# A change to a kernel

A Trainium2 kernel in raw Bass for eight cores. Each change is traced through the code before it is run; then its result is given, and at the end why.

## The inputs

From the reference program:

~~~python
kernel_name = 'mk_recurrent_d1_jaxref_1024_4e6351'
~~~

The reference program's inputs, by name, type and shape, before any split over the cores:

~~~text
L0_attn_x: float32 [2, 8192, 1024]
L0_attn_Wq: float32 [1024, 1024]
L0_attn_bq: float32 [1024]
L0_attn_Wk: float32 [1024, 1024]
L0_attn_bk: float32 [1024]
L0_attn_Wv: float32 [1024, 1024]
L0_attn_bv: float32 [1024]
L0_attn_Wo: float32 [1024, 1024]
L0_attn_bo: float32 [1024]
L0_ffn_W_fc: float32 [4096, 1024]
L0_ffn_ln_w: float32 [4096]
L0_ffn_ln_b: float32 [4096]
L0_ffn_W_proj: float32 [1024, 4096]
~~~

## The kernel

This version passes the check below. Parts that the changes do not touch are left out, as marked.

~~~python
import numpy as np
from contextlib import ExitStack
import ml_dtypes
import concourse.bass as bass
import concourse.mybir as mybir
F32 = mybir.dt.float32
BF16 = mybir.dt.bfloat16
AF = mybir.ActivationFunctionType
ALU = mybir.AluOpType
AXX = mybir.AxisListType.X
D = 1024
HP = 8
FF = 4096
HCN = FF // 128
SEQ = 8192
NG = SEQ // 512
OWN = SEQ // 4
LN_EPS = 1e-5
ABS_EPS = 1e-6
def build():
    nc = bass.Bass("TRN2", target_bir_lowering=False)
    def inp(name, shape, dt=F32):
        return nc.dram_tensor(name, shape, dt, kind="ExternalInput").ap()
# ... lines 24 to 34 left out
    lnw_i = inp("lnw", [128, HCN])
    lnb_i = inp("lnb", [128, HCN])
    tabk = inp("tabk", [NG, 128, 4096], BF16)
    tabq = inp("tabq", [4, 128, 4096], BF16)
    ind_i = inp("ind", [128, 1024], BF16)
    mask_i = inp("mask", [128, 512], BF16)
    y = nc.dram_tensor("y", [OWN, D], F32, kind="ExternalOutput").ap()
    K_dram = nc.dram_tensor("K_dram", [HP, 128, SEQ], BF16).ap()
    V_dram = nc.dram_tensor("V_dram", [HP, 128, 64 * 192], BF16).ap()
    xn_dram = nc.dram_tensor("xn_dram", [4, 128, 4096], BF16).ap()
    z_dram = nc.dram_tensor("z_dram", [HCN, 128, OWN], F32).ap()
    wp_dram = nc.dram_tensor("wp_dram", [HCN, 128, D], BF16).ap()
    es = ExitStack()
    def sb(name, shape, dt=F32):
        return es.enter_context(nc.sbuf_tensor(name, shape, dt))
    S = nc.alloc_semaphore
    identb = sb("identb", [128, 128], BF16)
    ones_f = sb("ones_f", [128, 128])
    epscol = sb("epscol", [128, 1])
    ones_b = sb("ones_b", [128, 128], BF16)
    masks = sb("masks", [128, 512], BF16)
    bqc = sb("bqc", [128, 8])
    bkc = sb("bkc", [128, 8])
    bvc = sb("bvc", [128, 8])
    lnwc = sb("lnwc", [128, HCN])
    lnbc = sb("lnbc", [128, HCN])
    uacc = sb("uacc", [16, 4])
    udiag = sb("udiag", [16, 16])
    bias8 = sb("bias8", [128, 8])
    gsum = sb("gsum", [128, 64])
    gs2 = sb("gs2", [128, 2])
    thr = sb("thr", [128, 4])
    Q_sb = sb("Q_sb", [128, HP * OWN], BF16)
    psS = [es.enter_context(nc.psum_tensor(f"psS{i}", [128, 1024], F32)) for i in range(2)]
    pb = [es.enter_context(nc.psum_tensor(f"pb{i}", [128, 512], F32)) for i in range(4)]
    esA = ExitStack()
    sbA = lambda name, shape, dt=F32: esA.enter_context(nc.sbuf_tensor(name, shape, dt))
    ind_s = sbA("ind_s", [128, 1024], BF16)
    sq = [sbA(f"sq{i}", [128, 1024], BF16) for i in range(2)]
    kr = [sbA(f"kr{i}", [128, 1024], BF16) for i in range(2)]
    kab = [sbA(f"kab{i}", [128, 1024], BF16) for i in range(2)]
# ... lines 76 to 95 left out
    acc1 = esW.enter_context(nc.sbuf_tensor("acc1", [128, D], F32))
    acc0 = esW.enter_context(nc.sbuf_tensor("acc0", [128, D], F32))
    zb = [esW.enter_context(nc.sbuf_tensor(f"zb{i}", [128, D], F32)) for i in range(3)]
    wo_sb = esW.enter_context(nc.sbuf_tensor("wo_sb", [128, 8 * D], BF16))
    esB = ExitStack()
    sbB = lambda name, shape, dt=F32: esB.enter_context(nc.sbuf_tensor(name, shape, dt))
    xn5 = sbB("xn5", [128, 4 * 4096], BF16)
    wfc = [sbB(f"wfc{i}", [128, D], BF16) for i in range(3)]
    zst = [sbB(f"zst{i}", [128, 512]) for i in range(4)]
    wfb = [sbB(f"wfb{i}", [128, D]) for i in range(3)]
    ta = sbB("ta", [128, D], BF16)
    tb = sbB("tb", [128, D], BF16)
    wpo = [sbB(f"wpo{i}", [128, D], BF16) for i in range(2)]
    Ksb = sbB("Ksb", [128, SEQ], BF16)
    Vsb = sbB("Vsb", [128, 64 * 192], BF16)
    Pb = [sbB(f"Pb{i}", [128, 1024], BF16) for i in range(5)]
    rs = [sbB(f"rs{i}", [128, 512]) for i in range(2)]
    cx = [sbB(f"cx{i}", [128, 512]) for i in range(2)]
    ey = [sbB(f"ey{i}", [128, 512]) for i in range(2)]
    esB.close()
    esD = ExitStack()
    sbD = lambda name, shape, dt=F32: esD.enter_context(nc.sbuf_tensor(name, shape, dt))
    wpp = sbD("wpp", [128, HCN * D], BF16)
    hT = [sbD(f"hT{i}", [128, HCN * 256], BF16) for i in range(2)]
    t1 = [sbD(f"t1{i}", [128, 512]) for i in range(2)]
    hsq = [sbD(f"hsq{i}", [128, D], BF16) for i in range(2)]
    hs = sbD("hs", [128, D])
    hs1 = sbD("hs1", [128, 256])
    hq1 = sbD("hq1", [128, 256])
    xf = [sbD(f"xf{i}", [128, D]) for i in range(2)]
    out = [sbD(f"out{i}", [128, D]) for i in range(2)]
    meanc = sbD("meanc", [128, 16])
    negmu = sbD("negmu", [128, 16])
    varc = sbD("varc", [128, 16])
    rstdc = sbD("rstdc", [128, 16])
    bob = sbD("bob", [128, D])
    esD.close()
    esW.close()
    s_const = S("const_by_gpsimd")
    q_const = S("q_const")
    q_c0 = S("q_const_of_projections")
    q_wk = [S(f"q_wk{i}") for i in range(4)]
    q_wv = S("q_wv")
    q_wq = S("q_wq")
    q_x = [S(f"q_x{i}") for i in range(4)]
    s_bst = S("bn_stats_done")
    s_mv = S("mean_var_done")
    s_lnv = S("ln_of_var")
# ... lines 144 to 173 left out
    s_r1 = S("pv_first_rounds")
    s_pv = S("pv")
    s_ue = S("unit_copied")
    s_sh = S("unit_halves_shifted")
    s_nr = S("unit_norm_steps")
    q_wf = [S(f"q_wf{i}") for i in range(3)]
    s_tn = S("ternary_steps")
    s_tern = S("ternary_done")
    q_wp = [S("q_wp0"), S("q_wp1")]
    q_xt = S("q_xt")
    s_fl = S("fc_low_half_done")
    s_f = S("fc_done")
    s_zc = S("fc_copied")
    q_z = [S(f"q_z{i}") for i in range(4)]
    q_w2 = S("q_w2")
    q_wo = S("q_wo")
    q_bo = S("q_bo")
    q_zb = [S(f"q_zb{i}") for i in range(3)]
    s_gelu = S("gelu_done")
    s_hsq = S("h_squared")
    s_ha = S("h_added")
    s_hqa = S("h2_summed")
    s_hr = S("h_sums_folded")
    s_cp = S("c_rows_pe")
    s_cc = S("c_rows_copied")
    s_st = S("h_stats_pe")
    s_sd = S("h_stats_dve")
    s_sa = S("h_stats_act")
    q_f = [S("q_f0"), S("q_f1")]
    s_pj = S("proj_done")
    s_t = S("t_steps")
    s_si = S("silu_done")
    s_wo = S("wo_done")
    s_o = S("out_steps")
    q_y = [S("q_y0"), S("q_y1")]
    KU = lambda g, p: 4 * g + 4 * (g // 4) + p
    QU = lambda s, p: 20 * s + 16 + p
    NU = 80
    NST = [16 * s + 10 for s in range(4)]
    UNITS = [(q, s) for q in range(8) for s in range(4)]
    G0 = [0]
    for q, s in UNITS:
        G0.append(G0[-1] + NST[s])
    NSTEP = G0[-1]
    def parts_of(s):
        d = 16 * s
        return ([[(kc, 0, 0)] for kc in range(d + 4)] +
                [[(d + 4 + i, 1, 0), (d + 12 + i, 3, 384)] for i in range(4)] +
                [[(d + 8 + i, 2, 0), (d + 9 + i, 2, 256)] for i in (0, 2)])
    STEPS = [(u, q, s, parts) for u, (q, s) in enumerate(UNITS) for parts in parts_of(s)]
    DIAG = [parts[0][0] >= 16 * s for (u, q, s, parts) in STEPS]
    NDIAG = [0]
# ... lines 226 to 231 left out
        at = G + 2 if u == 0 else max(G + 2, G0[u] + 4 + k // 2)
        AV1[at].append(G)
        AV2[at + 1].append(G)
    NB = 4 * HCN
    FILL0 = 64
    FILL = [0]
    hold = FILL0
    for G in range(NSTEP):
        k, n = G - G0[STEPS[G][0]], FILL[-1]
        if G < hold or k < 2 or 4 <= k < 7 or len(STEPS[G][3]) == 2:
            more = 0
        elif k < 4:
            more = 2 * k - 2
        else:
            more = 2 if n % 16 < 8 or n % 8 in (0, 3, 6) else 1
        more = min(more, 8 - n % 8, 8 * (NB + 1) - n)
        FILL.append(n + more)
        if more and (n + more) % 8 == 0:
            hold = G + 2
    assert FILL[-1] == 8 * (NB + 1)
    FDONE = [next(G for G in range(NSTEP) if FILL[G + 1] >= 8 * n + 16) for n in range(NB)]
    CROW_AT = {NSTEP - 50 + 8 * i: i for i in range(4)}
    BLOCKS_AT = {G: [n for n in range(NB) if FDONE[n] == G] for G in set(FDONE)}
    NORM = {}
    at = 0
    for u in range(31):
        at = max(at, G0[u + 1] + 2)
# ... lines 259 to 261 left out
    PREP, ORDER = {}, []
    nf, np_, todo, ends = 0, 0, [], []
    for G in range(NSTEP):
        if DIAG[G] or G in NORM or G < 26:
            continue
        if not todo and len(ends) >= 3 and G < ends[-3] + 10:
            continue
        if not todo:
            if nf < HCN and nf <= np_ + 1 and (nf < 3 or G > FDONE[4 * (nf - 3) + 3] + 1):
                ORDER.append(nf)
                nf += 1
            elif np_ < HCN and np_ < nf:
                ORDER.append(HCN + np_)
                np_ += 1
# ... lines 276 to 279 left out
        if not todo:
            ends.append(G)
    assert len(ORDER) == 64 and not todo
    TILE_AT = [ORDER.index(j) for j in range(64)]
    FREE_AT = {G0[4 * q + 3] + min(16 * r + 15, NST[3] - 1): (q + 1, r) for q in range(7) for r in range(4)}
# ... lines 285 to 288 left out
    def k_banks(g, p):
        return (v0[:], v1[:]) if g in (0, NG - 1) and p % 2 else (kA, kB)
    def v_banks(g, sub):
        return (kA, kB) if g == NG - 1 and sub % 2 else (v0[:], v1[:])
    cA, cB = pb[0], pb[1]
    fps = [pb[2], pb[3]]
    ops = [pb[2][:], pb[3][:], psS[0][:, 0:512], psS[0][:, 512:1024]]
    sqp = [pb[0][:, 0:256], pb[1][:, 0:256]]
    stp = [pb[0][:, 256:260], pb[1][:, 256:260]]
    wop = [psS[1][:, 0:512], psS[1][:, 512:1024]]
    GABS = [range(0)] * 2 + [range(5 * (g - 2), min(5 * (g - 1), 64)) for g in range(2, NG)]
# ... lines 300 to 312 left out
    def attn_over(e):
        e.wait_ge(s_pv, NSTEP)
        e.wait_ge(s_nr, 12 * 32)
    def ffn1_over(e):
        e.wait_ge(s_f, 4 * HCN)
        e.wait_ge(s_zc, 4 * HCN)
        for i in range(4):
            e.wait_ge(q_z[i], 16 * HCN)
    def prep_over(e):
        e.wait_ge(s_tern, 64)
        e.wait_ge(q_wp[0], 16 * 16)
        e.wait_ge(q_wp[1], 16 * 16)
    def sync_program(e):
        def load_x(g, sub):
            if g:
                e.wait_ge(s_xn, 4 * (g - 1) + sub + 1)
            r0 = 512 * g + 128 * sub
            e.dma_start(out=xt[:, sub * D:(sub + 1) * D], in_=x_kv[r0:r0 + 128, :]).then_inc(q_x[sub], 16)
        def load_tab(t):
            s, r = divmod(t, 5)
            if t >= 2:
                e.wait_ge(s_rope, 4 * (t - 1))
            src = tabq[s] if r == 4 else tabk[4 * s + r]
            e.dma_start(out=tab[t % 2][:], in_=src).then_inc(q_tab[t % 2], 16)
        def store_k(g, p):
            n = 4 * g + p
            e.wait_ge(s_rope, KU(g, p) + 1)
            e.dma_start(out=K_dram.rearrange("(r f) p c -> f p r c", f=4)[p][:, :, g * 512:(g + 1) * 512],
                        in_=kr[n % 4][:].rearrange("p (r c) -> p r c", r=2)).then_inc(q_ko[n % 4], 16)
        def store_v(g):
            e.wait_ge(s_vev, 8 * (g + 1))
            e.dma_start(out=V_dram.rearrange("q p (c v) -> p q c v", v=192)[:, :, 4 * g:4 * g + 4, :],
                        in_=Vst[g % 2][:].rearrange("p (q c v) -> p q c v", q=8, c=4)).then_inc(q_vo[g % 2], 16)
# ... lines 346 to 355 left out
        for g in range(NG):
# ... lines 357 to 378 left out
            if g:
                store_v(g)
            if g % 4 == 3 and t + 3 < 20:
                load_tab(t + 3)
        def load_kv(q, r):
            e.dma_start(out=Ksb[:, 2048 * r:2048 * (r + 1)],
                        in_=K_dram[q, :, 2048 * r:2048 * (r + 1)]).then_inc(q_kv[r], 16)
            e.dma_start(out=Vsb[:, 16 * 192 * r:16 * 192 * (r + 1)],
                        in_=V_dram[q, :, 16 * 192 * r:16 * 192 * (r + 1)]).then_inc(q_kv[r], 16)
# ... lines 388 to 402 left out
        for G in range(NSTEP):
            for n in BLOCKS_AT.get(G, []):
                hc, tt = divmod(n, 4)
                e.wait_ge(s_zc, n + 1)
                e.dma_start(out=z_dram[hc, :, tt * 512:(tt + 1) * 512], in_=zst[n % 4][:]).then_inc(q_z[n % 4], 16)
# ... lines 408 to 415 left out
        def load_xf(tc):
            if tc >= 2:
                e.wait_ge(s_o, 8 * (tc - 1))
            e.dma_start(out=xf[tc % 2][:], in_=x_kv[tc * 512:tc * 512 + 128, :]).then_inc(q_f[tc % 2], 16)
# ... lines 420 to 424 left out
            e.wait_ge(s_o, 8 * (tc + 1))
            e.dma_start(out=y[tc * 128:(tc + 1) * 128, :], in_=out[tc % 2][:]).then_inc(q_y[tc % 2], 16)
            if tc + 2 < 16:
                load_xf(tc + 2)
        e.wait_ge(q_y[0], 16 * 8)
        e.wait_ge(q_y[1], 16 * 8)
    def gpsimd_program(e):
        e.memset(identb[:], 0.0).then_inc(s_const, 1)
        e.wait_ge(s_const, 1)
        e.affine_select(out=identb[:], in_=identb[:], compare_op=ALU.not_equal, fill=1.0, base=0,
                        pattern=[[-1, 128]], channel_multiplier=1)
        e.memset(epscol[:], LN_EPS)
        e.memset(uacc[:], 0.0).then_inc(s_const, 1)
        wv = lambda w: w.rearrange("(c p) n -> p c n", p=128)
        wsv = lambda w: w[:].rearrange("p (c n) -> p c n", c=8)
        for p in range(4):
            e.dma_start(out=wsv(Wk_sb)[:, :, 256 * p:256 * (p + 1)],
                        in_=wv(Wk_p)[:, :, 256 * p:256 * (p + 1)]).then_inc(q_wk[p], 16)
        e.dma_start(out=wsv(Wv_sb), in_=wv(Wv)).then_inc(q_wv, 16)
        e.memset(ones_f[:], 1.0)
        e.memset(ones_b[:], 1.0)
        for i in range(2):
            ms = e.memset(Vst[i][:].rearrange("p (c v) -> p c v", v=192)[:, :, 64:128], 1.0)
        ms.then_inc(s_const, 1)
        def load_g(j):
            if j >= 2:
                e.wait_ge(s_gabs, j - 1)
            src = WfT[j] if j < 32 else WpT[j - 32]
            e.dma_start(out=gt[j % 2][:], in_=src).then_inc(q_g[j % 2], 16)
        for g in range(NG):
            s, k = divmod(g, 4)
            e.wait_ge(s_xev, 4 * g + 1)
            if k == 0 and s >= 2:
                e.wait_ge(s_k, QU(s - 2, 3) + 1)
                e.wait_ge(q_xn, 16 * (s - 1))
            e.tensor_copy(out=xo[s % 2][:].rearrange("p (f t) -> p f t", f=8)[:, :, 128 * k:128 * (k + 1)],
                          in_=xnT[g % 2][:].rearrange("p (f t) -> p f t", f=8)[:, :, 0:128]).then_inc(s_xo, 1)
            if k == 3:
                e.wait_ge(s_xo, 4 * (s + 1))
                e.dma_start(out=xn_dram[s], in_=xo[s % 2][:]).then_inc(q_xn, 16)
            if g == 1:
# ... lines 466 to 469 left out
        def load_w(n):
            j = ORDER[n]
            src = WfT[j] if j < HCN else WpT[j - HCN]
            e.dma_start(out=wfb[n % 3][:], in_=src).then_inc(q_wf[n % 3], 16)
        e.memset(acc1[:], 0.0)
        e.memset(acc0[:], 0.0).then_inc(s_const, 1)
        load_w(0)
        load_w(1)
# ... lines 478 to 489 left out
        def load_z(k):
            b, i = divmod(k, 8)
            if k >= 3:
                e.wait_ge(s_gelu, k - 2)
            e.dma_start(out=zb[k % 3][:].rearrange("p (c t) -> p c t", c=4),
                        in_=z_dram.rearrange("c p t -> p c t")[:, 4 * i:4 * i + 4, 256 * b:256 * (b + 1)]
                        ).then_inc(q_zb[k % 3], 16)
# ... lines 497 to 500 left out
    def tensor_program(e):
        e.wait_ge(s_const, 2)
        def transpose_x(g, sub):
            w = 4 * g + sub
            e.wait_ge(s_xn, w + 1)
            if w >= 2:
                e.wait_ge(s_xev, w - 1)
            for fc in range(8):
                tr = e.transpose(tr_ps[w % 2][:, fc * 128:(fc + 1) * 128], xnb[w % 2][:, fc * 128:(fc + 1) * 128],
                                 identb[:])
            tr.then_inc(s_tr, 1)
        def project_k(g, p):
# ... lines 513 to 515 left out
            if g == 0:
                e.wait_ge(q_wk[p], 16)
            if g == NG - 1 and p == 1:
                e.wait_ge(s_vev, 8 * g)
            if u:
                e.wait_ge(s_kev, 2 * (u - 1) if p == 0 and g % 4 == 0 or g in (0, NG - 1) and p else 2 * u)
            for ab, bank in enumerate(k_banks(g, p)):
                for fc in range(8):
                    c = fc * D + 256 * p + 128 * ab
                    mm = e.matmul(bank, Wk_sb[:, c:c + 128], xnT[g % 2][:, fc * 512:(fc + 1) * 512],
                                  start=(fc == 0), stop=(fc == 7))
            mm.then_inc(s_k, 1)
        def project_q(s, p):
            u = QU(s, p)
# ... lines 530 to 540 left out
            for ab in range(2):
                for fc in range(8):
                    c = fc * D + 256 * p + 128 * ab
                    mm = e.matmul(banks[ab], Wq_sb[:, c:c + 128], xo[s % 2][:, fc * 512:(fc + 1) * 512],
                                  start=(fc == 0), stop=(fc == 7))
            mm.then_inc(s_k, 1)
        def project_v(g, sub):
            v = 4 * g + sub
# ... lines 549 to 553 left out
            elif v:
                e.wait_ge(s_vev, 2 * v)
            if sub == 0 and g and g % 4 == 0:
                e.wait_ge(s_kev, 2 * (QU(g // 4 - 1, 3) + 1))
            if sub == 0 and g == NG - 1:
                e.wait_ge(s_kev, 2 * (QU(3, 3) + 1))
            for fc in range(8):
                for half, bank in enumerate(v_banks(g, sub)):
                    mm = e.matmul(bank, xnT[g % 2][:, fc * 512 + sub * 128:fc * 512 + (sub + 1) * 128],
                                  Wv_sb[:, fc * D + 512 * half:fc * D + 512 * (half + 1)],
                                  start=(fc == 0), stop=(fc == 7))
            mm.then_inc(s_v, 1)
        def norms(u, p, bank):
            e.wait_ge(s_sq, u + 1)
            e.matmul(bank[:], ind_s[:, 128 * p:128 * (p + 1)], sq[u % 2][:, 0:512], start=(p == 0), stop=False)
            e.matmul(bank[:], ind_s[:, 512 + 128 * p:512 + 128 * (p + 1)], sq[u % 2][:, 512:1024],
                     start=False, stop=(p == 3)).then_inc(s_ind, 1)
# ... lines 571 to 647 left out
        e.wait_ge(s_bd, 2)
        e.matmul(pb[2][:, 0:16], ones_f[0:16, :], udiag[:], start=True, stop=True).then_inc(s_bp, 1)
        e.wait_ge(s_gd, 1)
        e.matmul(pb[3][:, 0:2], ones_f[:], gs2[:], start=True, stop=True).then_inc(s_gp, 1)
        project_v(g, 3)
        e.wait_ge(s_xev, 4 * NG)
        e.wait_ge(s_kev, 2 * NU)
        def scores(G):
# ... lines 656 to 664 left out
            for kc, a, o in parts:
                w = 512 - 128 * a
                e.matmul(b[:, o:o + w], Ksb[0:64, 128 * kc:128 * (kc + 1)], Q_sb[0:64, qc + 128 * a:qc + 512],
                         start=True, stop=True)
                mm = e.matmul(b[:, 512 + o:512 + o + w], Ksb[64:128, 128 * kc:128 * (kc + 1)],
                              Q_sb[64:128, qc + 128 * a:qc + 512], start=True, stop=True, tile_position=(64, 0))
            mm.then_inc(s_S, 1)
        def weigh(H, kind, second):
            u, q, s, parts = STEPS[H]
            if not second:
# ... lines 675 to 678 left out
                else:
                    e.wait_ge(s_ex, H + 1)
                if H == G0[u] and u:
                    e.wait_ge(s_ue, u)
            P = Pb[H % 5]
            first = H == G0[u] and not second
            for n, (kc, a, o) in enumerate(parts):
                last = H == G0[u + 1] - 1 and second and n == len(parts) - 1
                w = 512 - 128 * a
                wA, wB = Vsb[:, 192 * kc:192 * kc + 128], Vsb[:, 192 * kc + 64:192 * kc + 192]
                pA, pB = P[:, o:o + w], P[:, 512 + o:512 + o + w]
                oA, oB = cA[:, 128 * a:512], cB[:, 128 * a:512]
                if kind == 0:
                    e.matmul(oA, wA[0:64], pA[0:64], start=first, stop=last)
                    mm = e.matmul(oB, wB[64:128], pB[64:128], start=first, stop=last, tile_position=(64, 0))
                else:
                    e.matmul(oB, wB[0:64], pB[0:64], start=first, stop=last)
                    mm = e.matmul(oA, wA[64:128], pA[64:128], start=first, stop=last, tile_position=(64, 0))
            mm.then_inc(s_pv if second else s_r1, 1)
        def ffn_low(n, fc):
            hc, tt = divmod(n, 4)
            if fc == 0:
                if n == 0:
# ... lines 702 to 707 left out
                if n >= 2:
                    e.wait_ge(s_zc, n - 1)
            mm = e.matmul(fps[n % 2][:], wfc[hc % 3][0:64, fc * 128:(fc + 1) * 128],
                          xn5[0:64, tt * 4096 + fc * 512:tt * 4096 + (fc + 1) * 512], start=(fc == 0), stop=False)
            if fc == 7:
                mm.then_inc(s_fl, 1)
        def ffn_high(n, fc):
            hc, tt = divmod(n, 4)
            if fc == 0:
                e.wait_ge(s_fl, n + 1)
            mm = e.matmul(fps[n % 2][:], wfc[hc % 3][64:128, fc * 128:(fc + 1) * 128],
                          xn5[64:128, tt * 4096 + fc * 512:tt * 4096 + (fc + 1) * 512], start=False, stop=(fc == 7),
                          tile_position=(64, 0))
            if fc == 7:
                mm.then_inc(s_f, 1)
        def ffn_slot(k):
            m, fc = divmod(k, 8)
            if m < NB:
                ffn_low(m, fc)
            if m:
                ffn_high(m - 1, fc)
        def c_row(i):
            if i == 0:
                e.wait_ge(s_tern, 64)
            e.wait_ge(s_zc, NB)
            if i >= 2:
                e.wait_ge(s_cc, i - 1)
            a = (acc1, acc0)[i // 2]
            e.matmul(fps[i % 2][:], ones_f[:], a[:, 512 * (i % 2):512 * (i % 2) + 512],
                     start=True, stop=True).then_inc(s_cp, 1)
        for G in range(NSTEP + 4):
            if G < NSTEP:
                scores(G)
            if AV1[G] + AV2[G] and AV1[G - 1]:
                e.wait_ge(s_r1, AV1[G - 1][-1] + 1)
            elif AV1[G] + AV2[G] and AV2[G - 1]:
                e.wait_ge(s_pv, AV2[G - 1][-1] + 1)
            for H in AV2[G]:
                weigh(H, G % 2, True)
            for H in AV1[G]:
                weigh(H, G % 2, False)
# ... lines 749 to 754 left out
        def out_proj(k):
            tc, half = divmod(k, 2)
            if k == 0:
                e.wait_ge(q_wo, 16)
            if k % 8 == 0:
                e.wait_ge(s_nr, 12 * (28 + tc // 4 + 1))
            if k >= 2:
                e.wait_ge(s_o, 4 * (k - 2) + 2)
            for cc in range(8):
                mm = e.matmul(wop[half], Q_sb[:, cc * OWN + tc * 128:cc * OWN + (tc + 1) * 128],
                              wo_sb[:, cc * D + half * 512:cc * D + (half + 1) * 512],
                              start=(cc == 0), stop=(cc == 7))
            mm.then_inc(s_wo, 1)
        def ffn_out(k, groups):
            tc, half = divmod(k, 2)
            b = tc // 2
            if groups[0] == 0:
# ... lines 772 to 775 left out
                if k >= 4:
                    e.wait_ge(s_t, 2 * (k - 4) + 1)
            for i in groups:
                if k % 4 == 0:
                    e.wait_ge(s_gelu, 8 * b + i + 1)
                for hc in range(4 * i, 4 * i + 4):
                    c = hc * 256 + (tc % 2) * 128
                    mm = e.matmul(ops[k % 4], hT[b % 2][:, c:c + 128],
                                  wpp[:, hc * D + half * 512:hc * D + (half + 1) * 512],
                                  start=(hc == 0), stop=(hc == HCN - 1))
            if groups[-1] == 7:
                mm.then_inc(s_pj, 1)
        def sum_squares(k):
            b, i = divmod(k, 8)
            e.wait_ge(s_hsq, k + 1)
            if k == 0:
                e.wait_ge(s_ue, 32)
            elif i == 0 and b >= 2:
                e.wait_ge(s_sd, 4 * (b - 1))
            for j in range(4):
                mm = e.matmul(sqp[b % 2], ones_b[:], hsq[k % 2][:, 256 * j:256 * (j + 1)],
                              start=(i == 0 and j == 0), stop=(i == 7 and j == 3))
            mm.then_inc(s_hqa, 1)
        def stats(b):
            e.wait_ge(s_hr, 2 * (b + 1))
            for t in range(2):
                e.matmul(stp[b % 2][:, t:t + 1], hs1[:, 128 * t:128 * (t + 1)], ones_f[:, 0:1], start=True, stop=True)
                mm = e.matmul(stp[b % 2][:, 2 + t:3 + t], hq1[:, 128 * t:128 * (t + 1)], ones_f[:, 0:1],
                              start=True, stop=True)
            mm.then_inc(s_st, 1)
        out_proj(0)
        out_proj(1)
        for i in range(8):
            for k in range(4):
                ffn_out(k, [i])
            if i == 6:
                stats(0)
            for k in ([0], [1], [2, 3], [4, 5], [6, 7], [8], [9, 10], [11])[i]:
                sum_squares(k)
        for k in range(4, 32):
            b, i = divmod(k, 4)
            ffn_out(k, list(range(8)))
            if i == (2 if b == 1 else 0):
                stats(b)
            if b == 1:
                for j in ([12, 13], [14, 15, 16, 17], [18, 19], [20, 21, 22, 23])[i]:
                    sum_squares(j)
            for j in ([2], [3, 4], [5, 6], [7])[i] if b == 1 else [k]:
# ... lines 824 to 827 left out
    def scalar_program(e):
        e.wait_ge(s_const, 2)
        def rstd(g):
            e.wait_ge(s_mv, 4 * (g + 1))
            if g:
                e.wait_ge(s_rst, g)
            if g >= 2:
                e.wait_ge(s_xn, 4 * (g - 1))
            e.activation(out=lnv[:], in_=mv[g % 2][:].rearrange("p (s k) -> p s k", k=2)[:, :, 1], func=AF.Ln,
                         bias=epscol[:]).then_inc(s_lnv, 1)
            e.wait_ge(s_lnv, g + 1)
            e.activation(out=rst[g % 2][:], in_=lnv[:], func=AF.Exp, scale=-0.5).then_inc(s_rst, 1)
        def copy_x(g, sub):
            w = 4 * g + sub
            e.wait_ge(s_tr, w + 1)
            if sub == 0 and g >= 2:
                e.wait_ge(s_xo, g - 1)
            e.copy(out=xnT[g % 2][:].rearrange("p (f t) -> p f t", f=8)[:, :, sub * 128:(sub + 1) * 128],
                   in_=tr_ps[w % 2].rearrange("p (f t) -> p f t", f=8)).then_inc(s_xev, 1)
        def copy_qk(u, p, banks, bias):
            e.wait_ge(s_k, u + 1)
            if u >= 2:
                e.wait_ge(s_m, u - 1)
            for ab in range(2):
                e.activation(out=kab[u % 2][:, 512 * ab:512 * (ab + 1)], in_=banks[ab], func=AF.Identity,
                             bias=bias[:, 2 * p + ab:2 * p + ab + 1]).then_inc(s_kev, 1)
        def copy_v(g, sub):
            v = 4 * g + sub
            e.wait_ge(s_v, v + 1)
            if sub == 0 and g >= 2:
                e.wait_ge(q_vo[g % 2], 16 * (g // 2))
            for half, bank in enumerate(v_banks(g, sub)):
                dst = Vst[g % 2][:].rearrange("p (q c k d) -> p q c k d", q=8, c=4, k=3)
                e.copy(out=dst[:, 4 * half:4 * half + 4, sub, 0:3:2, :],
                       in_=bank.rearrange("p (q k d) -> p q k d", q=4, k=2)).then_inc(s_vev, 1)
        def gabs(j):
            e.wait_ge(q_g[j % 2], 16 * (j // 2 + 1))
            if j:
                e.wait_ge(s_gabs, j)
            e.activation(out=gjunk[:], in_=gt[j % 2][:], func=AF.Abs, accum_out=gsum[:, j:j + 1]).then_inc(s_gabs, 1)
        rstd(0)
        for sub in range(4):
            copy_x(0, sub)
        e.wait_ge(q_c0, 16 * 3)
        e.wait_ge(s_const, 3)
        copy_qk(KU(0, 0), 0, (kA, kB), bkc)
        rstd(1)
        for p in range(1, 4):
            copy_qk(KU(0, p), p, k_banks(0, p), bkc)
        for sub in range(4):
            copy_x(1, sub)
        copy_qk(KU(1, 0), 0, (kA, kB), bkc)
        copy_v(0, 0)
        for p in range(1, 4):
            copy_qk(KU(1, p), p, (kA, kB), bkc)
            copy_v(0, p)
        rstd(2)
        for sub in range(4):
            copy_x(2, sub)
            copy_v(1, sub)
        for g in range(2, NG - 1):
            js = list(GABS[g])
            copy_qk(KU(g, 0), 0, (kA, kB), bkc)
            rstd(g + 1)
            copy_v(g, 0)
# ... lines 893 to 919 left out
        e.wait_ge(s_ba, 1)
        e.activation(out=bias8[:], in_=bias8[:], func=AF.Exp, scale=0.5).then_inc(s_ba, 1)
        copy_v(NG - 1, 3)
        e.wait_ge(s_tr, 4 * NG)
        e.wait_ge(s_gabs, 64)
        e.wait_ge(s_rope, NU)
        e.wait_ge(s_bd, 4)
        for G in range(NSTEP):
            q = STEPS[G][1]
            e.wait_ge(s_S, G + 1)
            if G >= 5:
                e.wait_ge(s_pv, G - 4)
            e.activation(out=Pb[G % 5][:], in_=psS[G % 2][:], func=AF.Exp, scale=0.125,
                         bias=bias8[:, q:q + 1]).then_inc(s_ex, 1)
        def gelu(k):
            b, i = divmod(k, 8)
            h = hT[b % 2][:, 1024 * i:1024 * (i + 1)]
            e.wait_ge(q_zb[k % 3], 16 * (k // 3 + 1))
            if i == 0 and b >= 2:
                e.wait_ge(s_pj, 4 * (b - 1))
                e.wait_ge(s_ha, 8 * (b - 1))
            e.activation(out=h, in_=zb[k % 3][:], func=AF.Gelu).then_inc(s_gelu, 1)
        def square(k):
            b, i = divmod(k, 8)
            if k == 0:
                e.wait_ge(s_pv, NSTEP)
            if k >= 2:
                e.wait_ge(s_hqa, k - 1)
            e.wait_ge(s_gelu, k + 1)
            e.activation(out=hsq[k % 2][:], in_=hT[b % 2][:, 1024 * i:1024 * (i + 1)],
                         func=AF.Square).then_inc(s_hsq, 1)
        def rstd_h(b):
            e.wait_ge(s_sd, 4 * (b + 1))
            e.activation(out=varc[:, 2 * b:2 * b + 2], in_=varc[:, 2 * b:2 * b + 2], func=AF.Ln,
                         bias=epscol[:]).then_inc(s_sa, 1)
            e.wait_ge(s_sa, 2 * b + 1)
            e.activation(out=rstdc[:, 2 * b:2 * b + 2], in_=varc[:, 2 * b:2 * b + 2], func=AF.Exp,
                         scale=-0.5).then_inc(s_sa, 1)
        def gate(k):
            tc, half = divmod(k, 2)
            e.wait_ge(s_t, 2 * k + 2)
            if half == 0 and tc >= 2:
                e.wait_ge(q_y[tc % 2], 16 * (tc // 2))
            e.activation(out=out[tc % 2][:, 512 * half:512 * (half + 1)], in_=t1[k % 2][:], func=AF.Tanh,
                         scale=0.5).then_inc(s_si, 1)
# ... lines 965 to 985 left out
        for b in range(1, 8):
            head = 4 if b == 1 else 2
            for k in range(8 * b + 8, 8 * b + 16 if b < 7 else 0):
                if k == 8 * b + 8 + head:
                    rstd_h(b)
                if k % 2 == 0 and k > 8 * b + 8 + head:
                    gate(4 * b + (k % 8 - head) // 2 - 1)
                gelu(k)
# ... lines 994 to 998 left out
    def vector_program(e):
        e.wait_ge(s_const, 2)
        def stats(g):
            for sub in range(4):
                w = 4 * g + sub
                e.wait_ge(q_x[sub], 16 * (g + 1))
                if w >= 4:
                    e.wait_ge(s_mv, w - 3)
                for hf in range(2):
                    e.bn_stats(out=bst[:, 12 * sub + 6 * hf:12 * sub + 6 * hf + 6],
                               in_=xt[:, sub * D + 512 * hf:sub * D + 512 * (hf + 1)]).then_inc(s_bst, 1)
            for sub in range(4):
                w = 4 * g + sub
                e.wait_ge(s_bst, 2 * w + 2)
                if sub == 0 and g >= 2:
                    e.wait_ge(s_rst, g - 1)
                e.bn_aggr(out=mv[g % 2][:, 2 * sub:2 * sub + 2],
                          in_=bst[:, 12 * sub:12 * sub + 12]).then_inc(s_mv, 1)
        def normalise(g, sub):
            w = 4 * g + sub
            e.wait_ge(s_rst, g + 1)
            if w >= 2:
                e.wait_ge(s_tr, w - 1)
            e.tensor_scalar(out=xnb[w % 2][:], in0=xt[:, sub * D:(sub + 1) * D], scalar1=mv[g % 2][:, 2 * sub:2 * sub + 1],
                            scalar2=rst[g % 2][:, sub:sub + 1], op0=ALU.subtract, op1=ALU.mult).then_inc(s_xn, 1)
# ... lines 1024 to 1043 left out
        def rotate_k(g, p):
            n = 4 * g + p
            if n >= 4:
                e.wait_ge(q_ko[n % 4], 16 * (n // 4))
            rotate(KU(g, p), p, g + g // 4, kr[n % 4][:].rearrange("p (k t) -> p k t", k=2))
        def rotate_q(s, p):
            rotate(QU(s, p), p, 5 * s + 4,
                   Q_sb[:].rearrange("p (k f t) -> p f k t", k=2, f=4)[:, p, :, s * 512:(s + 1) * 512])
        def max_k(g):
            e.wait_ge(s_ind, KU(g, 3) + 1)
            e.reduce_max(uacc[:, 2:3], ku[0:16, :], axis=AXX).then_inc(s_uk, 1)
            e.wait_ge(s_uk, 2 * g + 1)
            e.tensor_max(uacc[:, 0:1], uacc[:, 0:1], uacc[:, 2:3]).then_inc(s_uk, 1)
        def max_q(s):
            e.wait_ge(s_ind, QU(s, 3) + 1)
            e.reduce_max(uacc[:, 3:4], qu[0:16, :], axis=AXX).then_inc(s_uq, 1)
            e.wait_ge(s_uq, 2 * s + 1)
            e.tensor_max(uacc[:, 1:2], uacc[:, 1:2], uacc[:, 3:4]).then_inc(s_uq, 1)
# ... lines 1062 to 1083 left out
        for g in range(2, NG):
            more = g + 1 < NG
            if more:
                stats(g + 1)
            rotate_k(g, 0)
            if g % 4 == 0:
                max_q(g // 4 - 1)
            else:
                max_k(g - 1)
            if more:
                normalise(g + 1, 0)
                normalise(g + 1, 1)
            rotate_k(g, 1)
            if more:
                normalise(g + 1, 2)
                normalise(g + 1, 3)
# ... lines 1100 to 1113 left out
        e.wait_ge(s_gabs, 64)
        e.reduce_sum(gs2[:], gsum[:].rearrange("p (w j) -> p w j", w=2), axis=AXX).then_inc(s_gd, 1)
        e.wait_ge(s_bp, 1)
        e.reduce_max(bias8[:], pb[2][:, 0:16].rearrange("p (q h) -> p q h", h=2), axis=AXX).then_inc(s_bd, 1)
        e.wait_ge(s_gp, 1)
        e.tensor_scalar(out=thr[:, 0:2], in0=pb[3][:, 0:2], scalar1=0.5 / (D * FF), scalar2=0.5 * ABS_EPS,
                        op0=ALU.mult, op1=ALU.add).then_inc(s_gd, 1)
        e.wait_ge(s_gd, 2)
# ... lines 1122 to 1125 left out
        def ternary(n, i):
            j = ORDER[n]
            w, hc, b = j // HCN, j % HCN, n % 3
            c = 2 * sum(o < HCN for o in ORDER[:n]) + 5 * sum(o >= HCN for o in ORDER[:n])
            if i == 0:
                e.wait_ge(q_wf[b], 16 * (n // 3 + 1))
                if n:
                    e.wait_ge(s_tern, n)
                e.tensor_scalar(out=ta[:], in0=wfb[b][:], scalar1=thr[:, w:w + 1], scalar2=None,
                                op0=ALU.is_gt).then_inc(s_tn, 1)
            elif i == 1:
                e.tensor_scalar(out=tb[:], in0=wfb[b][:], scalar1=thr[:, 2 + w:3 + w], scalar2=None,
                                op0=ALU.is_lt).then_inc(s_tn, 1)
            elif i == 2 and w == 0:
                e.wait_ge(s_tn, c + 2)
                if hc >= 3:
                    e.wait_ge(s_f, 4 * (hc - 2))
                e.tensor_sub(wfc[hc % 3][:], ta[:], tb[:]).then_inc(s_tern, 1)
            elif i == 2:
                e.wait_ge(s_tn, c + 2)
                e.tensor_sub(ta[:], ta[:], tb[:]).then_inc(s_tn, 1)
            elif i == 3:
                if hc == 0:
                    e.wait_ge(s_const, 4)
                if hc >= 2:
                    e.wait_ge(q_wp[hc % 2], 16 * (hc // 2))
                e.wait_ge(s_tn, c + 3)
                e.tensor_scalar_mul(wpo[hc % 2][:], ta[:], lnwc[:, hc:hc + 1]).then_inc(s_tn, 1)
            elif i == 4:
                e.wait_ge(s_tn, c + 3)
                e.scalar_tensor_tensor(out=acc0[:], in0=ta[:], scalar=lnbc[:, hc:hc + 1], in1=acc0[:],
                                       op0=ALU.mult, op1=ALU.add).then_inc(s_tn, 1)
            else:
                e.wait_ge(s_tn, c + 4)
                e.tensor_add(acc1[:], acc1[:], wpo[hc % 2][:]).then_inc(s_tern, 1)
        def unit_copy(u):
            e.wait_ge(s_pv, G0[u + 1])
            if u >= 2:
                e.wait_ge(s_nr, 12 * (u - 1))
            e.tensor_copy(out=cx[u % 2][:], in_=cA[:])
            e.tensor_copy(out=ey[u % 2][:], in_=cB[:]).then_inc(s_ue, 1)
        def unit_end(u, i):
            q, s = UNITS[u]
            x, y, r = cx[u % 2], ey[u % 2], rs[u % 2]
            k, step = divmod(i - 2, 3)
            c = slice(128 * k, 128 * (k + 1))
            qc = q * OWN + s * 512 + 128 * k
            if i == 0:
                e.wait_ge(s_ue, u + 1)
                e.tensor_copy(out=r[0:64, :], in_=x[64:128, :])
                e.tensor_copy(out=r[64:128, :], in_=y[0:64, :]).then_inc(s_sh, 1)
            elif i == 1:
                e.wait_ge(s_sh, 2 * u + 1)
                e.tensor_copy(out=x[64:128, :], in_=y[64:128, :]).then_inc(s_sh, 1)
            elif step == 0:
                e.wait_ge(s_sh, 2 * u + 2)
                e.reciprocal(out=r[:, c], in_=r[:, c]).then_inc(s_nr, 1)
            elif step == 1:
                e.wait_ge(s_nr, 12 * u + i - 2)
                e.tensor_mul(x[:, c], x[:, c], r[:, c]).then_inc(s_nr, 1)
            else:
                e.wait_ge(s_nr, 12 * u + i - 2)
                e.tensor_scalar_add(Q_sb[:, qc:qc + 128], x[:, c], bvc[:, q:q + 1]).then_inc(s_nr, 1)
        def ffn_copy(n):
            e.wait_ge(s_f, n + 1)
            if n >= 4:
                e.wait_ge(q_z[n % 4], 16 * (n // 4))
            e.tensor_copy(out=zst[n % 4][:], in_=fps[n % 2][:]).then_inc(s_zc, 1)
        def c_copy(i):
            a = (acc1, acc0)[i // 2]
            e.wait_ge(s_cp, i + 1)
            e.tensor_copy(out=a[:, 512 * (i % 2):512 * (i % 2) + 512], in_=fps[i % 2][:]).then_inc(s_cc, 1)
        for G in range(NSTEP):
# ... lines 1199 to 1201 left out
            for n in BLOCKS_AT.get(G, []):
                ffn_copy(n)
            if u and G == G0[u] + 1:
                unit_copy(u - 1)
            if DIAG[G]:
# ... lines 1207 to 1209 left out
                P = Pb[G % 5][:].rearrange("p (h t) -> p h t", h=2)
                if np2 == 1:
                    P = P[:, :, 0:128]
                    m = masks[:, 128 * i:128 * (i + 1)].rearrange("p (h t) -> p h t", h=1).broadcast_to([128, 2, 128])
                elif a == 3:
                    P = P.rearrange("p h (k t) -> p h k t", t=128)[:, :, 0:4:3, :]
                    m = masks[:, 128 * i:128 * (i + 1)].rearrange("p (h k t) -> p h k t", h=1, k=1
                                                                  ).broadcast_to([128, 2, 2, 128])
                else:
                    P = P.rearrange("p h (k t) -> p h k t", t=128)[:, :, 0:4:2, :]
                    m = masks[:, 128 * i:128 * (i + 2)].rearrange("p (h k t) -> p h k t", h=1, k=2
                                                                  ).broadcast_to([128, 2, 2, 128])
                e.tensor_mul(P, P, m).then_inc(s_mask, 1)
            if G in NORM:
                unit_end(*NORM[G])
            if G in PREP:
                ternary(*PREP[G])
            if G - 1 in CROW_AT:
                c_copy(CROW_AT[G - 1])
        unit_copy(31)
        for i in range(14):
            unit_end(31, i)
        def add_h(k):
            b, i = divmod(k, 8)
            h = hT[b % 2][:, 1024 * i:1024 * (i + 1)]
            e.wait_ge(s_gelu, k + 1)
            if i == 0:
                if b:
                    e.wait_ge(s_hr, 2 * b)
                e.tensor_copy(out=hs[:], in_=h).then_inc(s_ha, 1)
            else:
                e.wait_ge(s_ha, k)
                e.tensor_add(hs[:], hs[:], h).then_inc(s_ha, 1)
        def fold(b):
            e.wait_ge(s_ha, 8 * (b + 1))
            if b:
                e.wait_ge(s_st, b)
            e.reduce_sum(hs1[:], hs[:].rearrange("p (c t) -> p t c", c=4), axis=AXX).then_inc(s_hr, 1)
            e.wait_ge(s_hqa, 8 * (b + 1))
            e.tensor_copy(out=hq1[:], in_=sqp[b % 2]).then_inc(s_hr, 1)
        def h_stats(b):
            c = slice(2 * b, 2 * b + 2)
            e.wait_ge(s_st, b + 1)
            e.tensor_scalar_mul(meanc[:, c], stp[b % 2][:, 0:2], 1.0 / FF).then_inc(s_sd, 1)
            e.wait_ge(s_sd, 4 * b + 1)
            e.tensor_scalar_mul(negmu[:, c], meanc[:, c], -1.0).then_inc(s_sd, 1)
            e.tensor_mul(meanc[:, c], meanc[:, c], meanc[:, c]).then_inc(s_sd, 1)
            e.wait_ge(s_sd, 4 * b + 3)
            e.scalar_tensor_tensor(out=varc[:, c], in0=stp[b % 2][:, 2:4], scalar=1.0 / (128 * FF),
                                   in1=meanc[:, c], op0=ALU.mult, op1=ALU.subtract).then_inc(s_sd, 1)
        def gate_in(k):
            tc, half = divmod(k, 2)
            c = slice(512 * half, 512 * (half + 1))
            t = t1[k % 2]
            e.wait_ge(s_pj, k + 1)
            if k % 4 == 0:
                e.wait_ge(s_sa, 2 * (tc // 2 + 1))
            if k >= 2:
                e.wait_ge(s_o, 4 * (k - 1))
            e.scalar_tensor_tensor(out=t[:], in0=acc1[:, c], scalar=negmu[:, tc:tc + 1], in1=ops[k % 4],
                                   op0=ALU.mult, op1=ALU.add).then_inc(s_t, 1)
            e.wait_ge(s_t, 2 * k + 1)
            e.scalar_tensor_tensor(out=t[:], in0=t[:], scalar=rstdc[:, tc:tc + 1], in1=acc0[:, c],
                                   op0=ALU.mult, op1=ALU.add).then_inc(s_t, 1)
        def gate_out(k):
            tc, half = divmod(k, 2)
            c = slice(512 * half, 512 * (half + 1))
            o, t = out[tc % 2], t1[k % 2]
            e.wait_ge(s_si, k + 1)
            e.scalar_tensor_tensor(out=o[:, c], in0=o[:, c], scalar=1.0, in1=t[:],
                                   op0=ALU.add, op1=ALU.mult).then_inc(s_o, 1)
            if k == 0:
                e.wait_ge(q_bo, 16)
            e.wait_ge(s_wo, k + 1)
            e.wait_ge(s_o, 4 * k + 1)
            e.tensor_add(t[:], wop[half], bob[:, c]).then_inc(s_o, 1)
            e.wait_ge(s_o, 4 * k + 2)
            e.tensor_mul(o[:, c], o[:, c], t[:]).then_inc(s_o, 1)
            if half == 0:
                e.wait_ge(q_f[tc % 2], 16 * (tc // 2 + 1))
            e.wait_ge(s_o, 4 * k + 3)
            e.scalar_tensor_tensor(out=o[:, c], in0=o[:, c], scalar=0.5, in1=xf[tc % 2][:, c],
                                   op0=ALU.mult, op1=ALU.add).then_inc(s_o, 1)
        for k in range(8):
            add_h(k)
        fold(0)
        for b in range(8):
            more = b + 1 < 8
            if more:
                add_h(8 * b + 8)
                add_h(8 * b + 9)
            h_stats(b)
            gate_in(4 * b)
            for i in range(4):
                if i < 3:
                    if more:
                        add_h(8 * b + 10 + 2 * i)
                    gate_in(4 * b + i + 1)
                    if more:
                        add_h(8 * b + 11 + 2 * i)
                gate_out(4 * b + i)
            if more:
                fold(b + 1)
    with nc.Block() as block:
        block.sync(sync_program)
        block.tensor(tensor_program)
        block.scalar(scalar_program)
        block.vector(vector_program)
        block.gpsimd(gpsimd_program)
    es.close()
    return nc
BF = ml_dtypes.bfloat16
def kv_rows(m):
    rows = []
    for g in range(NG):
        for t in [m] + [i for i in range(4) if i != m]:
            rows.append(np.arange((4 * g + t) * 128, (4 * g + t + 1) * 128))
    return np.concatenate(rows)
def own_rows(m):
    return np.concatenate([np.arange((4 * g + m) * 128, (4 * g + m + 1) * 128) for g in range(NG)])
def eo_perm():
    i = np.arange(D // 2).reshape(4, 1, 128)
    return np.concatenate([2 * i, 2 * i + 1], axis=1).reshape(D)
def rope_tables(pos):
    i = np.arange(D // 2, dtype=np.float32)
    fc = np.power(np.float32(10000.0), -2.0 * i / np.float32(D)).astype(np.float32)
    n = len(pos) // 512
    ang = pos.astype(np.float32)[None, :] * fc[:, None]
    cs = np.stack([np.cos(ang), np.sin(ang)], axis=0).reshape(2, 4, 128, n, 512)
    return np.ascontiguousarray(cs.transpose(3, 2, 1, 0, 4)).reshape(n, 128, 4096).astype(BF)
def prep_core(inp, c):
    b, m = divmod(c, 4)
    f = lambda k: np.asarray(inp[k], np.float32)
    x = f("L0_attn_x")
# ... lines 1344 to 1373 left out
_CACHE = {}
def _get_nc():
    if "nc" not in _CACHE:
        _CACHE["nc"] = build()
    return _CACHE["nc"]
def kernel(**inputs):
    from concourse.bass_utils import run_bass_kernel_spmd
    nc = _get_nc()
    in_maps = [prep_core(inputs, c) for c in range(8)]
    res = run_bass_kernel_spmd(nc, in_maps, core_ids=list(range(8)))
    out = np.zeros((2, SEQ, D), np.float32)
    for c in range(8):
        b, m = divmod(c, 4)
        out[b][own_rows(m)] = res.results[c]["y"]
    return out
~~~

## The check

Each version is built for the chip and then run in the instruction-level simulator with its race detector on. The run must end, and the outputs must be finite and agree with the reference within bounds. A version can fail by a data race, a semaphore race, a deadlock, NaN or inf, wrong values, a read of memory that it has not written, or a refusal by the build. The simulator fills memory that was never written with NaN and refuses most reads of bytes that still belong to an earlier tile.

## Change 1, to the kernel above

~~~diff
--- before.py
+++ after.py
@@ -52,6 +52,7 @@
     ones_f = sb("ones_f", [128, 128])
     epscol = sb("epscol", [128, 1])
     ones_b = sb("ones_b", [128, 128], BF16)
+    pick = sb("pick", [128, 2])
     masks = sb("masks", [128, 512], BF16)
     bqc = sb("bqc", [128, 8])
     bkc = sb("bkc", [128, 8])
@@ -119,8 +120,6 @@
     hT = [sbD(f"hT{i}", [128, HCN * 256], BF16) for i in range(2)]
     t1 = [sbD(f"t1{i}", [128, 512]) for i in range(2)]
     hsq = [sbD(f"hsq{i}", [128, D], BF16) for i in range(2)]
-    hs = sbD("hs", [128, D])
-    hs1 = sbD("hs1", [128, 256])
     hq1 = sbD("hq1", [128, 256])
     xf = [sbD(f"xf{i}", [128, D]) for i in range(2)]
     out = [sbD(f"out{i}", [128, D]) for i in range(2)]
@@ -191,7 +190,6 @@
     q_zb = [S(f"q_zb{i}") for i in range(3)]
     s_gelu = S("gelu_done")
     s_hsq = S("h_squared")
-    s_ha = S("h_added")
     s_hqa = S("h2_summed")
     s_hr = S("h_sums_folded")
     s_cp = S("c_rows_pe")
@@ -442,6 +440,12 @@
                         in_=wv(Wk_p)[:, :, 256 * p:256 * (p + 1)]).then_inc(q_wk[p], 16)
         e.dma_start(out=wsv(Wv_sb), in_=wv(Wv)).then_inc(q_wv, 16)
         e.memset(ones_f[:], 1.0)
+        e.memset(pick[:], 0.0).then_inc(s_const, 1)
+        e.wait_ge(s_const, 3)
+        e.memset(pick[64:128, 0:1], 1.0).then_inc(s_const, 1)
+        e.wait_ge(s_const, 4)
+        e.memset(pick[0:64, 1:2], 1.0).then_inc(s_const, 1)
+        e.wait_ge(s_const, 5)
         e.memset(ones_b[:], 1.0)
         for i in range(2):
             ms = e.memset(Vst[i][:].rearrange("p (c v) -> p c v", v=192)[:, :, 64:128], 1.0)
@@ -793,14 +797,16 @@
             elif i == 0 and b >= 2:
                 e.wait_ge(s_sd, 4 * (b - 1))
             for j in range(4):
-                mm = e.matmul(sqp[b % 2], ones_b[:], hsq[k % 2][:, 256 * j:256 * (j + 1)],
-                              start=(i == 0 and j == 0), stop=(i == 7 and j == 3))
+                c = slice(256 * j, 256 * (j + 1))
+                first, last = i == 0 and j == 0, i == 7 and j == 3
+                e.matmul(sqp[b % 2][0:64, :], ones_b[:, 0:64], hsq[k % 2][:, c], start=first, stop=last)
+                mm = e.matmul(sqp[b % 2][64:128, :], ones_b[:, 0:64], hT[b % 2][:, 1024 * i:1024 * (i + 1)][:, c],
+                              start=first, stop=last, tile_position=(0, 64))
             mm.then_inc(s_hqa, 1)
         def stats(b):
-            e.wait_ge(s_hr, 2 * (b + 1))
+            e.wait_ge(s_hr, b + 1)
             for t in range(2):
-                e.matmul(stp[b % 2][:, t:t + 1], hs1[:, 128 * t:128 * (t + 1)], ones_f[:, 0:1], start=True, stop=True)
-                mm = e.matmul(stp[b % 2][:, 2 + t:3 + t], hq1[:, 128 * t:128 * (t + 1)], ones_f[:, 0:1],
+                mm = e.matmul(stp[b % 2][:, 2 * t:2 * t + 2], hq1[:, 128 * t:128 * (t + 1)], pick[:],
                               start=True, stop=True)
             mm.then_inc(s_st, 1)
         out_proj(0)
@@ -869,7 +875,7 @@
         for sub in range(4):
             copy_x(0, sub)
         e.wait_ge(q_c0, 16 * 3)
-        e.wait_ge(s_const, 3)
+        e.wait_ge(s_const, 6)
         copy_qk(KU(0, 0), 0, (kA, kB), bkc)
         rstd(1)
         for p in range(1, 4):
@@ -937,7 +943,7 @@
             e.wait_ge(q_zb[k % 3], 16 * (k // 3 + 1))
             if i == 0 and b >= 2:
                 e.wait_ge(s_pj, 4 * (b - 1))
-                e.wait_ge(s_ha, 8 * (b - 1))
+                e.wait_ge(s_hqa, 8 * (b - 1))
             e.activation(out=h, in_=zb[k % 3][:], func=AF.Gelu).then_inc(s_gelu, 1)
         def square(k):
             b, i = divmod(k, 8)
@@ -1146,7 +1152,7 @@
                 e.tensor_sub(ta[:], ta[:], tb[:]).then_inc(s_tn, 1)
             elif i == 3:
                 if hc == 0:
-                    e.wait_ge(s_const, 4)
+                    e.wait_ge(s_const, 7)
                 if hc >= 2:
                     e.wait_ge(q_wp[hc % 2], 16 * (hc // 2))
                 e.wait_ge(s_tn, c + 3)
@@ -1229,33 +1235,20 @@
         unit_copy(31)
         for i in range(14):
             unit_end(31, i)
-        def add_h(k):
-            b, i = divmod(k, 8)
-            h = hT[b % 2][:, 1024 * i:1024 * (i + 1)]
-            e.wait_ge(s_gelu, k + 1)
-            if i == 0:
-                if b:
-                    e.wait_ge(s_hr, 2 * b)
-                e.tensor_copy(out=hs[:], in_=h).then_inc(s_ha, 1)
-            else:
-                e.wait_ge(s_ha, k)
-                e.tensor_add(hs[:], hs[:], h).then_inc(s_ha, 1)
         def fold(b):
-            e.wait_ge(s_ha, 8 * (b + 1))
+            e.wait_ge(s_hqa, 8 * (b + 1))
             if b:
                 e.wait_ge(s_st, b)
-            e.reduce_sum(hs1[:], hs[:].rearrange("p (c t) -> p t c", c=4), axis=AXX).then_inc(s_hr, 1)
-            e.wait_ge(s_hqa, 8 * (b + 1))
             e.tensor_copy(out=hq1[:], in_=sqp[b % 2]).then_inc(s_hr, 1)
         def h_stats(b):
             c = slice(2 * b, 2 * b + 2)
             e.wait_ge(s_st, b + 1)
-            e.tensor_scalar_mul(meanc[:, c], stp[b % 2][:, 0:2], 1.0 / FF).then_inc(s_sd, 1)
+            e.tensor_scalar_mul(meanc[:, c], stp[b % 2][:, 0:4:2], 1.0 / (64 * FF)).then_inc(s_sd, 1)
             e.wait_ge(s_sd, 4 * b + 1)
             e.tensor_scalar_mul(negmu[:, c], meanc[:, c], -1.0).then_inc(s_sd, 1)
             e.tensor_mul(meanc[:, c], meanc[:, c], meanc[:, c]).then_inc(s_sd, 1)
             e.wait_ge(s_sd, 4 * b + 3)
-            e.scalar_tensor_tensor(out=varc[:, c], in0=stp[b % 2][:, 2:4], scalar=1.0 / (128 * FF),
+            e.scalar_tensor_tensor(out=varc[:, c], in0=stp[b % 2][:, 1:4:2], scalar=1.0 / (64 * FF),
                                    in1=meanc[:, c], op0=ALU.mult, op1=ALU.subtract).then_inc(s_sd, 1)
         def gate_in(k):
             tc, half = divmod(k, 2)
@@ -1290,23 +1283,14 @@
             e.wait_ge(s_o, 4 * k + 3)
             e.scalar_tensor_tensor(out=o[:, c], in0=o[:, c], scalar=0.5, in1=xf[tc % 2][:, c],
                                    op0=ALU.mult, op1=ALU.add).then_inc(s_o, 1)
-        for k in range(8):
-            add_h(k)
         fold(0)
         for b in range(8):
             more = b + 1 < 8
-            if more:
-                add_h(8 * b + 8)
-                add_h(8 * b + 9)
             h_stats(b)
             gate_in(4 * b)
             for i in range(4):
                 if i < 3:
-                    if more:
-                        add_h(8 * b + 10 + 2 * i)
                     gate_in(4 * b + i + 1)
-                    if more:
-                        add_h(8 * b + 11 + 2 * i)
                 gate_out(4 * b + i)
             if more:
                 fold(b + 1)
~~~

### Trace

1. Diff in order.
 - `pick` [128, 2] fp32 is added to the long-lived SBUF group.
 - `hs`, `hs1` leave group D, so later D tensors move down.
 - Semaphore `s_ha` goes.
 - gpsimd gains three memsets of `pick`, with `s_const` increments and waits.
 - `sum_squares` issues two 64-column matmuls into the two halves of `sqp`, one on `hsq`, one on `hT`.
 - `stats` multiplies `hq1` by `pick`, waiting `s_hr` at b+1.
 - Scalar's `s_const` wait goes 3 to 6; gelu's `s_ha` wait becomes `s_hqa`; vector's `s_const` wait goes 4 to 7.
 - `add_h` and its calls go; `fold` keeps only the `hq1` copy; `h_stats` reads `stp` with stride 2.

2. `s_const` count. Increments, all from gpsimd: identb 1, uacc 2, pick zero 3, pick[64:128, 0:1] 4, pick[0:64, 1:2] 5, the second `Vst` memset 6, acc0 7. The old values 3 and 4 for Vst and acc0 become 6 and 7, which matches the two edited waits. The waits at 2 in the tensor, scalar and vector programs still mean identb and uacc. No other engine increments it in the printed lines. A use in an omitted line cannot be checked.

3. Do the partial memsets of `pick` race with the zero fill? `e.wait_ge(s_const, 3)` stands between the zero fill and the first partial write, and waits at 4 and 5 follow the next two. Result: column 0 is 1 on partitions 64..127, column 1 is 1 on 0..63. Start partitions 0 and 64 are quadrant starts, and the operand is fp32 SBUF. The tensor engine reads `pick` long after scalar's wait for 6 has led to `s_kev`, which tensor waits on (`e.wait_ge(s_kev, 2 * NU)`). `ones_b` precedes the increment to 6 as well.

4. `sum_squares` operands. Stationary `ones_b[:, 0:64]` is K=128, M=64 in bf16; moving `hsq[..][:, c]` and `hT` slices are 128x256 bf16. Outputs are partitions 0..63 and 64..127, 256 fp32 columns, inside one bank. The second starts at partition 64 and carries `tile_position=(0, 64)`; the Trainium skill's TensorE page says the column tile follows the output's start partition and the row follows the SBUF start, here 64 and 0. Both agree.

5. Can the two groups clear each other's bits? The PSUM page of the Trainium skill puts the zero region at the bank times the written 32-partition quadrants. The first group writes quadrants 0 and 1, the second 2 and 3. With i=0, j=0 both start; with i=7, j=3 both stop; middle trips add in their own quadrants. The same page warns of different row tiles in one bank; these are different column tiles, which it says may share a bank at the same time.

6. Other groups of that bank. `stp[b % 2]` is columns 256..259 of the same bank. `stats(b)` starts after `s_hr` >= b+1, which follows `fold(b)`, which waits `s_hqa` >= 8(b+1). So group b is closed and copied before its bits are cleared. Group b+2 first waits `s_sd` >= 4(b+1), the end of `h_stats(b)`. Group b+1 sits in the other bank. At k=0 the wait `s_ue` 32 releases cA and cB. No open group is cleared and no vector read overlaps a tensor write.

7. Is `hT` written before the new read? For k=0, `e.wait_ge(s_hsq, 1)`: square(0) waited `s_gelu` >= 1 before incrementing. For k=63 the values are 64 and 64. The chunk `1024*i` with c of 256 columns is one of four hc blocks, so the sum covers all 32 blocks over eight trips.

8. Overwriting `hT`: gelu at i=0, b=2 now waits `s_hqa` >= 8, i.e. sum_squares(0..7), the last readers of block 0. At b=7 it waits 48, blocks 0..5, and block 5 is the previous holder of `hT[1]`. The increment is on the second matmul, and matmuls complete in program order per the TensorE page.

9. Does this new wait make a cycle? The neighbouring wait needs `s_pj` >= 4(b-1). For b=2 that is ffn_out(3, [7]), issued after sum_squares 0..10. For b=3 it is ffn_out(7), issued after sum_squares up to 19, and 16 are needed. Later, `stats(b-2)` precedes the last ffn_out of block b-2, and it already demands the full count through `fold`. The new wait therefore adds no stronger condition.

10. Vector order. Vector runs unit_end(31), `fold(0)`, `h_stats(0)`. sum_squares(0..7) lies at tensor i=0..4 and stats(0) at i=6, so `fold(0)` can meet `s_hqa` 8 first. At b=1, stats(1) is at k=6; sum 12..17 is issued at k=4 and 5, enough for 16. `fold(1)` follows gate_out(3) as before. For b=7 fold needs 64. `s_hr` now rises once per fold, so `b + 1` is exact.

11. `hq1` reuse: `fold(b)` waits `s_st` >= b, the increment on the last matmul of stats(b-1). That closes the overwrite.

12. Arithmetic. `stp[:, 2t]` sums partitions 64..127: 64 copies of the column sum of h. `stp[:, 2t+1]` gives 64 copies of the sum of squares. `0:4:2` takes columns 0 and 2, `1:4:2` takes 1 and 3; both scale by 1/(64*FF). Mean and E[h^2] are right for both t. Each vector instruction there has at most one PSUM input.

13. Space and moved addresses. Long-lived tensors printed total 35564 bytes, now 35572; group W is 36864, group B 131072: 203508 in all, about 9 KiB below about 208 KiB. Group A is partly unseen and its total cannot be formed; the growth in tensor sizes is 8 bytes.

 From D's base, `hq1` moves 111616 to 106496, `xf` 112640 to 107520, `out` 120832 to 115712, `bob` 129280 to 124160. In B, Vsb is 83968..108544, Pb to 118784, rs to 122880, cx to 126976, ey to 131072. So `hq1` lies on Vsb, `xf` on Vsb's tail and Pb, `out` on Pb, rs and cx, `bob` on cx and ey.

14. Are those old bytes finished? Vector's `hq1` write follows `unit_copy(31)`, which waits `s_pv` NSTEP, the last Vsb read. Scalar's `out` write waits `s_t`, after vector finished unit_end(31). `attn_over` waits both `s_pv` NSTEP and `s_nr` 12*32, covering Vsb, Pb, rs, cx and ey. The first `xf` and `bob` loads are issued in omitted lines, so which waits they follow is not visible; that stays a residual doubt.

15. Forecast: no fault is found in the printed lines. The riskiest new access is tensor's read of `hT` in `sum_squares`, closed against its writer by `e.wait_ge(s_hsq, k + 1)` and against overwrite by `e.wait_ge(s_hqa, 8 * (b - 1))`. The main doubt is the moved `xf` and `bob` under unseen load waits. A pass is expected.

Verdict before the run: it passes the check (chance of passing: 84 in 100).

### Result

The version passed the check. It also gave the right result on a Trainium2 chip.

## Why change 1 passed

A near version failed with a data race:

~~~text
RaceCondition: Serialization hazard (Pool instruction with Q7 core 0 writing SBUF partitions 64-79 then Pool instruction with Q7 core 4 writing SBUF partitions 64-79): the earlier instruction is Pool instruction #16 and engine Pool is only synchronized with Pool instructions through #15 when the current instruction issues; two Q7 cores both reading, or both writing, the same 16 SBUF partitions at the same time can corrupt data and hang the Pool engine (seen on trn2 hardware). Make the Pool engine wait for the earlier instruction's completion before it issues the current one.
Earlier instruction:
[cut]
~~~

From that version to this one:

~~~diff
--- before.py
+++ after.py
@@ -443,6 +443,8 @@
         e.memset(pick[:], 0.0).then_inc(s_const, 1)
         e.wait_ge(s_const, 3)
-        e.memset(pick[64:128, 0:1], 1.0)
-        e.memset(pick[0:64, 1:2], 1.0)
+        e.memset(pick[64:128, 0:1], 1.0).then_inc(s_const, 1)
+        e.wait_ge(s_const, 4)
+        e.memset(pick[0:64, 1:2], 1.0).then_inc(s_const, 1)
+        e.wait_ge(s_const, 5)
         e.memset(ones_b[:], 1.0)
         for i in range(2):
@@ -874,5 +876,5 @@
             copy_x(0, sub)
         e.wait_ge(q_c0, 16 * 3)
-        e.wait_ge(s_const, 4)
+        e.wait_ge(s_const, 6)
         copy_qk(KU(0, 0), 0, (kA, kB), bkc)
         rstd(1)
@@ -1151,5 +1153,5 @@
             elif i == 3:
                 if hc == 0:
-                    e.wait_ge(s_const, 5)
+                    e.wait_ge(s_const, 7)
                 if hc >= 2:
                     e.wait_ge(q_wp[hc % 2], 16 * (hc // 2))
~~~

The fragile place is the run of gpsimd memsets whose operands start at different partitions. Q7 cores are counted from an operand's start partition. So `e.memset(pick[64:128, 0:1], 1.0)` puts core 0 on partitions 64-79, while a memset starting at partition 0, such as the one of `ones_b`, puts core 4 there. The near version issued both bare `pick` memsets with no increment or wait before `e.memset(ones_b[:], 1.0)`. Its message says core 0, then core 4, wrote 64-79, with Pool synchronized only through #15 while the earlier instruction was #16. It does not print the pair. The first is the `pick[64:128, 0:1]` memset, the only printed Pool instruction whose operand starts at 64. The second is likely the `ones_b` memset, the next one from partition 0 that covers 64-79: `pick[0:64, 1:2]` does not.

The version that passed puts `.then_inc(s_const, 1)` on that memset and `e.wait_ge(s_const, 4)` behind it, so it has completed before any later memset starting at 0 issues. Before it, `e.wait_ge(s_const, 3)` settles the zero fill, where core 4 held 64-79. The rule comes from the message. The Trainium skill's GPSIMD page agrees that consecutive Pool instructions are no barrier between cores. Whether `e.wait_ge(s_const, 5)` is also needed was not run.

The `hT`, `s_hqa` and `sqp` orders hold as printed.

The trace in hindsight. The forecast was right. Step 3 came nearest: it quoted `e.wait_ge(s_const, 3)` and named the waits at 4 and 5. It asked only about races with the zero fill, though, and never put the start-64 memset beside the later `ones_b` memset on the same partitions, so the real hazard was closed without being seen.

Step 8 is false in "the last readers of block 0": `ffn_out(3, [7])` reads `hT[0]` after `sum_squares(7)`, which is issued at i=4. The neighbouring wait `e.wait_ge(s_pj, 4 * (b - 1))` covers that read.

Step 14's doubt about `xf` and `bob` rested on left-out lines; the pass settles it for the simulator, and the chip run gave a right result.

To carry over. When a change adds Pool memsets that start at another partition than their neighbours, work out which Q7 core writes each 16 partitions, and check that a completion wait separates two instructions that put different cores on the same ones, even if they write different tensors.
